# A change to a kernel

A Trainium2 kernel in raw Bass. Each change is traced through the code before it is run; then its result is given, and at the end why.

## The inputs

The reference program's inputs, by name, type and shape:

~~~text
x: float32 [128, 64, 384]
adj: float32 [128, 64, 64]
L0_gnn_W_left: float32 [2, 384, 384]
L0_gnn_W_right: float32 [2, 384, 384]
L0_gnn_W_lin: float32 [2, 384, 384]
L0_gnn_b_lin: float32 [2, 384]
L0_gnn_ln_a: float32 [2, 384]
L0_gnn_ln_b: float32 [2, 384]
L1_gnn_Wl: float32 [2, 384, 384]
L1_gnn_bl: float32 [2, 384]
L1_gnn_Ws: float32 [2, 384, 384]
L1_gnn_bs: float32 [2, 384]
L1_gnn_Wr: float32 [2, 384, 384]
L1_gnn_br: float32 [2, 384]
L1_gnn_ln_w: float32 [2, 384]
L1_gnn_ln_b: float32 [2, 384]
~~~

## The kernel

This version passes the check below. Parts that the changes do not touch are left out, as marked.

~~~python
import numpy as np
import concourse.bass as bass
from concourse import mybir
from contextlib import ExitStack
F32 = mybir.dt.float32
F32R = mybir.dt.float32r
ALU = mybir.AluOpType
ACT = mybir.ActivationFunctionType
AX = mybir.AxisListType
GRAPHS, NODES, D = 128, 64, 384
LAYERS = 2
P = 128
KC = D // P
GT = 4
GROUPS = GRAPHS * NODES // (GT * P)
PAIR = 2
STEPS = GROUPS // PAIR
INST = LAYERS * PAIR
# ... lines 19 to 34 left out
        for which, steps in (("body", (body, body)), ("last", (body, last))):
# ... lines 36 to 45 left out
        return self.done(name, step) + CREDIT
    def free(self, name, step):
        which = "last" if isinstance(step, int) and step == STEPS - 1 else "body"
        return (step + 1) * self.jobs + self.need[which, name]
def following(k):
    return divmod((k + 1) % INST, PAIR)
def as_f32(ap):
    return ap.bitcast(F32)
def flat(ap):
    return ap.rearrange("p t i -> p (t i)")
def identity(pool, ident, zeroed, made):
    pool.memset(ident[:, :], 0.0).then_inc(zeroed, 1)
    pool.wait_ge(zeroed, 1)
    pool.affine_select(out=ident[:, :], in_=ident[:, :], compare_op=ALU.not_equal, fill=1.0, base=0,
                       pattern=[[-1, P]], channel_multiplier=1).then_inc(made, 1)
class Core:
    def __init__(self, nc, ctx, next_weights):
        def sb(name, shape, dt=F32):
            return ctx.enter_context(nc.sbuf_tensor("core_" + name, shape, dt))
        def sem(name):
            return ctx.enter_context(nc.semaphore("core_" + name))
        self.ident = sb("ident", [P, P])
        self.W = [[[sb(f"w{l}{m}{s}", [P, KC, D], F32R) for s in range(2)] for m in range(3)] for l in range(LAYERS)]
        self.X = [sb(f"x{g}", [P, GT, D]) for g in range(PAIR)]
        self.O = [sb(f"o{g}", [P, GT, D]) for g in range(PAIR)]
        self.A = [sb(f"a{g}", [P, GT, P]) for g in range(PAIR)]
        self.bank = [ctx.enter_context(nc.psum_tensor(f"core_bank{i}", [P, 512], F32)) for i in range(RING)]
        self.upair = ctx.enter_context(nc.psum_tensor("core_u", [P, PAIR, 512], F32))
        self.ubank = [self.upair[:, i] for i in range(PAIR)]
        self.next_mats = [(next_weights[m][l], l, m) for l in range(LAYERS) for m in range(3)]
        self.next_w_in = [sem(f"next_w_in{m}") for m in range(len(self.next_mats))]
        self.next_w_hi, self.next_w_lo = sem("next_w_hi"), sem("next_w_lo")
        self.next_x_in, self.next_a_in = sem("next_x_in"), sem("next_a_in")
        self.stored = [sem(f"stored{g}") for g in range(PAIR)]
        self.all_stored = (STEPS + 1) * 16
def network0(nc, core, x, x_t, adj, adj_t, w_left, w_right, w_lin_t, b_lin, ln_a, ln_b, mid, out):
    LEAD = 2
    BLOCK = 32
    def plan():
        order = []
        for k in range(INST):
            l, g = divmod(k, PAIR)
            pl, pg = divmod((k - 1) % INST, PAIR)
            order += [("N", l, g, i) for i in range(LEAD)]
            order += [("C", pl, pg, t) for t in range(GT)]
            order += [("N", l, g, i) for i in range(LEAD, 2 * KC)]
            order += [("H", l, g, t) for t in range(GT)]
        return order
    jobs = Plan(plan(), plan(), [], skips=[("N", *divmod(k, PAIR), 0) for k in range(INST)])
    def combined(it, l, g):
        return it + (l * PAIR + g == INST - 1)
    SLOTS = 4
    ctx = ExitStack()
    with ctx:
        def sb(name, shape, dt=F32):
            return ctx.enter_context(nc.sbuf_tensor("n0_" + name, shape, dt))
        def sem(name):
            return ctx.enter_context(nc.semaphore("n0_" + name))
        ident, W, X, O, A, bank, ubank = core.ident, core.W, core.X, core.O, core.A, core.bank, core.ubank
        bias, gain, beta = (sb(n, [P, LAYERS, D]) for n in ("bias", "gain", "beta"))
        AT = [sb(f"at{g}", [P, GT, P]) for g in range(PAIR)]
        F = sb("f", [P, KC, GT * P])
        SM = [sb(f"sm{g}", [P, GT, 2, P]) for g in range(PAIR)]
        HT = [[sb(f"ht{g}{s}", [P, KC, GT * P], F32R) for s in range(2)] for g in range(PAIR)]
        N = [sb(f"n{s}", [P, KC, 2, GT * P], F32R) for s in range(2)]
        HB = sb("hb", [P, SLOTS, D])
        HL = [sb(f"hl{s}", [P, GT, HLW], F32R) for s in range(2)]
        UM = [sb(f"um{k}", [P, 2, 2, P]) for k in range(2)]
        E = sb("e", [P, GT, P])
        PR = [sb(f"p{s}", [P, GT, P], F32R) for s in range(2)]
        half, mhalf = sb("half", [P, GT]), sb("mhalf", [P, GT])
        ST, MV = sb("st", [P, GT, 6]), sb("mv", [P, GT, 2])
        WS, SD, FC = sb("ws", [P, GT]), sb("sd", [P, GT]), sb("fc", [P, GT])
        ST2, MV2, VE = sb("st2", [P, GT, 6]), sb("mv2", [P, GT, 2]), sb("ve", [P, GT])
        RS, NB = ([sb(f"{n}{g}", [P, GT]) for g in range(PAIR)] for n in ("rs", "nb"))
        scratch, scratch2 = sb("scratch", [P, 8]), sb("scratch2", [P, 4, GT])
# ... lines 122 to 128 stand in the diff
        x_in, a_in, x_free, a_free = ([sem(f"{n}{g}") for g in range(PAIR)] for n in ("x_in", "a_in", "x_free", "a_free"))
# ... lines 130 to 136 stand in the diff
        var_ready, sd_ready, o_ready, var2_ready, rs_ready, nb_ready, o_out = (
            sem(n) for n in ("var_ready", "sd_ready", "o_ready", "var2_ready", "rs_ready", "nb_ready", "o_out"))
        v_done = sem("v_done")
        w_in = [[sem(f"w_in{m}{k}") for k in range(KC)] for m in range(len(stage))]
        c_in, w_hi, w_lo, zeroed, made = (sem(n) for n in ("c_in", "w_hi", "w_lo", "zeroed", "made"))
        MADE = 6
        xg = x.rearrange("(g t p) d -> g p t d", p=P, t=GT)
        og = out.rearrange("(g t p) d -> g p t d", p=P, t=GT)
        yg = mid.rearrange("(g t p) d -> g p t d", p=P, t=GT)
        ybg = mid.rearrange("(g r i) (c q j) -> g q i c r j", r=GT * P // BLOCK, i=BLOCK, q=P // BLOCK, j=BLOCK)
        ag = adj.rearrange("(g t q) j i -> g q j t i", q=2, t=GT)
        atg = adj_t.rearrange("(g t q) i j -> g q i t j", q=2, t=GT)
        LEFT, RIGHT, LIN = range(3)
# ... lines 150 to 160 stand in the diff
        def _(sp):
            def weight(m, k):
                sp.dma_start(stage[m][:, k], mats[m][0][k * P:(k + 1) * P]).then_inc(w_in[m][k], 16)
            def next_weight(i):
                sp.dma_start(raw[(i + 2) % RAW][:, :, :], core.next_mats[i][0].rearrange("(k p) h -> p k h", p=P)).then_inc(core.next_w_in[i], 16)
            def blocks(dst, src, sem):
                for q in range(2):
                    own = slice(q * NODES, (q + 1) * NODES)
                    sp.dma_start(dst[own, :, own], src[q]).then_inc(sem, 16)
            def load_x_t(step, g, c):
                sp.dma_start(F[:, c], x_t[step * PAIR + g][:, c]).then_inc(xt_in[c], 16)
            def load_x(step, g):
                sp.dma_start(X[g][:, :, :], xg[step * PAIR + g]).then_inc(x_in[g], 16)
            def store(step, g):
                sp.wait_ge(o_out, step * PAIR + g + 1)
                sp.dma_start(og[step * PAIR + g], O[g][:, :, :]).then_inc(stored[g], 16)
            for k in range(KC):
                load_x_t(0, 0, k)
                weight(0, k)
            for m in range(1, HEAD_MATS):
                for k in range(KC):
                    weight(m, k)
            sp.wait_ge(made, MADE)
            blocks(A[0], ag[0], a_in[0])
            blocks(AT[0], atg[0], a_in[0])
            for c in range(KC):
                sp.wait_ge(xt_lo, c + 1)
                load_x_t(0, 1, c)
            for l in range(LAYERS):
                for dst, src in ((bias, b_lin), (gain, ln_a), (beta, ln_b)):
                    sp.dma_start(dst[:, l], src[l].partition_broadcast(P)).then_inc(c_in, 16)
            for m in range(HEAD_MATS, len(mats)):
                for k in range(KC):
                    weight(m, k)
            blocks(A[1], ag[1], a_in[1])
            blocks(AT[1], atg[1], a_in[1])
            for g in range(PAIR):
                load_x(0, g)
            for i in range(2):
                sp.wait_ge(w_lo, (i + 3) * KC)
                next_weight(i)
# ... lines 202 to 209 stand in the diff
                sp.wait_ge(a_free[1], it + 1)
                blocks(A[1], ag[(it + 1) * PAIR + 1], a_in[1])
                turn(it, 0)
                turn(it, 1)
                sp.wait_ge(p_done, it * (2 * INST) + 2 * INST)
                blocks(AT[0], atg[(it + 1) * PAIR], a_in[0])
                for c in range(KC):
                    sp.wait_ge(t_lo, (it * PAIR + 1) * KC + c + 1)
                    load_x_t(it + 1, 0, c)
                for c in range(KC):
                    sp.wait_ge(xt_lo, (it * PAIR + 2) * KC + c + 1)
                    load_x_t(it + 1, 1, c)
                sp.wait_ge(x_free[0], it + 1)
                load_x(it + 1, 0)
                sp.wait_ge(p_done, it * (2 * INST) + 2 * INST + 2)
                blocks(AT[1], atg[(it + 1) * PAIR + 1], a_in[1])
                store(it, 0)
                sp.wait_ge(x_free[1], it + 1)
                load_x(it + 1, 1)
                store(it, 1)
            with sp.Fori(0, STEPS - 1, 1) as it:
                step(it)
            sp.wait_ge(a_free[0], STEPS)
            blocks(A[0], atg[0], core.next_a_in)
            for g in range(PAIR):
                turn(STEPS - 1, g)
            sp.wait_ge(xt_made, STEPS * PAIR * KC)
            for i in range(2, RAW):
                next_weight(i)
            for i in range(RAW, len(core.next_mats)):
                sp.wait_ge(core.next_w_lo, i - RAW + 1)
                next_weight(i)
            sp.wait_ge(x_free[0], STEPS)
            sp.wait_ge(stored[0], 2 * 16)
            sp.dma_start(X[0][:, :, :], og[0]).then_inc(core.next_x_in, 16)
            store(STEPS - 1, 0)
        @block.tensor
        def _(pe):
            pe.wait_ge(made, 1)
            for _ in range(WARM):
                pe.transpose(ubank[0][:, 0:P], ident[:, :], ident[:, :])
            pe.wait_ge(bank_full, jobs.ahead)
            def start(name, it):
                pe.wait_ge(drained, jobs.free(name, it))
                return bank[jobs.bank_of[name]]
            def weight_ready(l, g, kind, k=KC - 1):
                if g == 0:
                    pe.wait_ge(w_lo, (l * HEAD_MATS + kind) * KC + k + 1)
            def project_scores(it, l, g, i, absent=0):
                side, c = i // KC, i % KC
                ps = start(("N", l, g, i), it)
                for k in range(KC):
                    if i == 0:
                        if l == 0:
                            pe.wait_ge(xt_lo, (it * PAIR + g) * KC + k + 1)
                        else:
                            pe.wait_ge(t_lo, (it * PAIR + g) * KC + k + 1)
                    if c == 0:
                        weight_ready(l, g, side, k)
                    for j, (a, b) in enumerate(TERMS):
                        last = pe.matmul(ps[:, :], lhsT=W[l][side][a][:, k, c * P:(c + 1) * P],
                                         rhs=HT[g][b][:, k, :], start=(k == 0 and j == 0), stop=(k == KC - 1 and j == 2))
                last.then_inc(bank_full, 1 + absent)
            def scores(it, l, g):
                n = it * INST + (l * PAIR + g)
                pe.wait_ge(drained, jobs.drained(("N", l, g, 2 * KC - 1), it))
                for k in range(2):
                    pe.wait_ge(u_masked, n * 2 + (k + 1))
                    for t in range(2):
                        cols = slice((2 * k + t) * P, (2 * k + t + 1) * P)
                        for c in range(KC):
                            for j, (a, b) in enumerate(TERMS):
                                last = pe.matmul(ubank[k][:, t * 2 * P:(t + 1) * 2 * P], lhsT=HT[g][a][:, c, cols],
                                                 rhs=N[b][:, c, :, cols], start=(c == 0 and j == 0), stop=(c == KC - 1 and j == 2))
                    last.then_inc(u_full, 1)
            def project(it, l, g, t, absent=0):
                ps = start(("H", l, g, t), it)
                if t == 0:
                    weight_ready(l, g, LIN)
                for c in range(KC):
                    for j, (a, b) in enumerate(TERMS):
                        last = pe.matmul(ps[:, 0:D], lhsT=HT[g][a][:, c, t * P:(t + 1) * P],
                                         rhs=W[l][2][b][:, c, :], start=(c == 0 and j == 0), stop=(c == KC - 1 and j == 2))
                last.then_inc(bank_full, 1 + absent)
            def combine(it, l, g):
                n = it * INST + (l * PAIR + g)
                for t in range(GT):
                    ps = start(("C", l, g, t), combined(it, l, g))
                    pe.wait_ge(p_lo, n * 2 + (t // 2 + 1 + 2))
                    pe.wait_ge(hl_lo, n * GT + (t + 1 + SLOTS))
                    for j, (a, b) in enumerate(TERMS):
                        last = pe.matmul(ps[:, 0:HLW], lhsT=PR[a][:, t, :], rhs=HL[b][:, t, :], start=(j == 0), stop=(j == 2))
                    last.then_inc(bank_full, 1)
            def body(it, first=False, last=False):
                for k in range(INST):
                    l, g = divmod(k, PAIR)
                    none_before = first and k == 0
                    for i in range(LEAD):
                        project_scores(it, l, g, i, GT if none_before and i == LEAD - 1 else 0)
                    if not none_before:
                        combine(it if k else it - 1, *divmod((k - 1) % INST, PAIR))
                    for i in range(LEAD, 2 * KC):
                        project_scores(it, l, g, i)
                    project(it, l, g, 0)
                    project(it, l, g, 1)
                    scores(it, l, g)
                    project(it, l, g, 2)
                    project(it, l, g, 3, LEAD if last and k == INST - 1 else 0)
            body(0, first=True)
            with pe.Fori(1, STEPS - 1, 1) as it:
                body(it)
            body(STEPS - 1, last=True)
            combine(STEPS - 1, LAYERS - 1, PAIR - 1)
        @block.scalar
        def _(act):
            def split_weight(m, k):
                _, l, kind = mats[m]
                act.wait_ge(w_in[m][k], 16)
                act.activation(W[l][kind][0][:, k, :], stage[m][:, k], ACT.Copy).then_inc(w_hi, 1)
            def next_weight(i):
                _, l, m = core.next_mats[i]
                last_use = ("N", l, 1, (m + 1) * KC - 1) if m < LIN else ("H", l, 1, GT - 1)
                act.wait_ge(bank_full, jobs.done(last_use, STEPS - 1))
                act.wait_ge(core.next_w_in[i], 16)
                act.activation(W[l][m][0][:, :, :], raw[(i + 2) % RAW][:, :, :], ACT.Copy).then_inc(core.next_w_hi, 1)
            def split_x(it, g, c):
                if not (isinstance(it, int) and it == 0):
                    act.wait_ge(bank_full, jobs.done(("H", LAYERS - 1, g, GT - 1), it - 1))
                act.wait_ge(xt_in[c], (it * PAIR + g + 1) * 16)
                act.activation(HT[g][0][:, c, :], F[:, c, :], ACT.Copy).then_inc(ht_hi, 1)
            def split_t(it, l, g):
                act.wait_ge(bank_full, jobs.done(("H", l - 1, g, GT - 1), it))
                for c in range(KC):
                    act.wait_ge(xt_made, (it * PAIR + g) * KC + c + 1)
                    act.activation(HT[g][0][:, c, :], F[:, c, :], ACT.Relu).then_inc(ht_hi, 1)
            def split_n(it, l, g, which):
                for i in which:
# ... lines 347 to 355 stand in the diff
                n = it * INST + (l * PAIR + g)
                for k in range(2):
                    act.wait_ge(p_done, n * 2 + (k + 1 + 2))
                    act.activation(PR[0][:, 2 * k:2 * k + 2, :], E[:, 2 * k:2 * k + 2, :], ACT.Copy).then_inc(p_hi, 1)
            def split_h(it, l, g, t):
                act.wait_ge(drained, jobs.drained(("H", l, g, t), it))
                act.activation(HL[0][:, t, 0:D], HB[:, t % SLOTS, :], ACT.Copy).then_inc(hl_hi, 1)
            def normalise(it, g):
                act.wait_ge(nb_ready, it * PAIR + (g + 1))
                for t in range(GT):
                    ins = act.activation(O[g][:, t, :], O[g][:, t, :], ACT.Identity, bias=NB[g][:, t:t + 1], scale=RS[g][:, t:t + 1])
                ins.then_inc(o_out, 1)
            def body(it, first=False, last=False):
                for k in range(INST):
                    l, g = divmod(k, PAIR)
                    nl, ng = following(k)
                    if k == 0:
                        for c in range(KC):
                            split_x(it, ng, c)
                    split_n(it, l, g, range(0, LEAD))
                    if k == INST - 1 and not last:
                        for c in range(KC):
                            split_x(it + 1, ng, c)
# ... lines 379 to 395 stand in the diff
                    if k == 0 and first:
                        for m in range(HEAD_MATS, len(mats)):
                            for c in range(KC):
                                split_weight(m, c)
                    if last and k >= PAIR:
                        next_weight(4 * (k - PAIR))
                        next_weight(4 * (k - PAIR) + 1)
            for c in range(KC):
                split_x(0, 0, c)
                split_weight(0, c)
            for m in range(1, HEAD_MATS):
                for c in range(KC):
                    split_weight(m, c)
            body(0, first=True)
            with act.Fori(1, STEPS - 1, 1) as it:
                body(it)
            body(STEPS - 1, last=True)
            normalise(STEPS - 1, 0)
        @block.gpsimd
        def _(pool):
            identity(pool, ident, zeroed, made)
            for g in range(PAIR):
                pool.memset(A[g][:, :, :], 0.0).then_inc(made, 1)
                pool.memset(AT[g][:, :, :], 0.0).then_inc(made, 1)
            pool.memset(half[:, :], 0.5).then_inc(p_done, 2)
            pool.memset(scratch2[:, :, :], 0.0).then_inc(u_added, 2)
            pool.memset(mhalf[:, :], -0.5).then_inc(made, 1)
            pool.wait_ge(made, MADE)
            pool.memset(as_f32(HL[1][:, :, D:HLW]), 0.0).then_inc(p_lo, 2)
            pool.memset(as_f32(HL[0][:, :, D:HLW]), 1.0).then_inc(hl_lo, SLOTS)
            def next_weight(i):
                _, l, m = core.next_mats[i]
                pool.wait_ge(core.next_w_hi, i + 1)
                pool.tensor_tensor(W[l][m][1][:, :, :], raw[(i + 2) % RAW][:, :, :],
                                   as_f32(W[l][m][0][:, :, :]), ALU.subtract).then_inc(core.next_w_lo, 1)
            def carry_wait(k):
                pool.tensor_tensor(scratch2[:, k, :], half[:, :], half[:, :], ALU.mult)
            def split_x(it, g, c):
                pool.wait_ge(ht_hi, (it * INST + g) * KC + (c + 1))
                pool.tensor_tensor(HT[g][1][:, c, :], F[:, c, :], as_f32(HT[g][0][:, c, :]), ALU.subtract).then_inc(xt_lo, 1)
            def masks(it, g):
                first = isinstance(it, int) and it == 0 and g == 0
                if not first:
                    pool.wait_ge(u_masked, it * (2 * INST) + (2 * (PAIR + g + 1 - INST) + 2))
                pool.wait_ge(a_in[g], (it + 1) * 64)
                carry_wait(g)
                pool.affine_select(out=SM[g][:, :, 1, :], in_=A[g][:, :, :], compare_op=ALU.is_gt, fill=0.0, base=0,
                                   pattern=[[0, GT], [1, P]], channel_multiplier=-1)
                pool.affine_select(out=SM[g][:, :, 0, :], in_=AT[g][:, :, :], compare_op=ALU.is_ge, fill=0.0, base=0,
                                   pattern=[[0, GT], [-1, P]], channel_multiplier=1).then_inc(a_free[g], 1)
            def add_scores(it, l, g):
                n = it * INST + (l * PAIR + g)
                pool.wait_ge(p_lo, n * 2 + 2)
                for k in range(2):
                    pool.wait_ge(u_masked, n * 2 + (k + 1 + 2))
                    pool.tensor_tensor(E[:, 2 * k:2 * k + 2, :], UM[k][:, :, 0, :], UM[k][:, :, 1, :], ALU.add).then_inc(u_added, 1)
            def mask_exp(it, l, g):
                n = it * INST + (l * PAIR + g)
                for k in range(2):
                    pool.wait_ge(e_done, n * 2 + (k + 1))
                    pool.tensor_tensor(E[:, 2 * k:2 * k + 2, :], E[:, 2 * k:2 * k + 2, :], AT[g][:, 2 * k:2 * k + 2, :],
                                       ALU.mult).then_inc(p_done, 1)
            def split_p(it, l, g):
                n = it * INST + (l * PAIR + g)
                for k in range(2):
                    pool.wait_ge(p_hi, n * 2 + (k + 1))
                    pool.tensor_tensor(PR[1][:, 2 * k:2 * k + 2, :], E[:, 2 * k:2 * k + 2, :],
                                       as_f32(PR[0][:, 2 * k:2 * k + 2, :]), ALU.subtract).then_inc(p_lo, 1)
            def split_h(it, l, g, t):
                pool.wait_ge(hl_hi, (it * INST + (l * PAIR + g)) * GT + (t + 1))
                pool.tensor_tensor(HL[1][:, t, 0:D], HB[:, t % SLOTS, :], as_f32(HL[0][:, t, 0:D]), ALU.subtract).then_inc(hl_lo, 1)
            def deviation(it, l, g):
                pool.wait_ge(var_ready, it * INST + (l * PAIR + g + 1))
                pool.tensor_tensor(SD[:, :], MV[:, :, 1], half[:, :], ALU.pow).then_inc(sd_ready, 1)
            def final_deviation(it, g):
                pool.wait_ge(var2_ready, it * PAIR + (g + 1))
                pool.tensor_tensor(RS[g][:, :], VE[:, :], mhalf[:, :], ALU.pow).then_inc(rs_ready, 1)
            def body(it, first=False, last=False):
                for k in range(INST):
                    l, g = divmod(k, PAIR)
                    nl, ng = following(k)
                    if not nl and not (k and last):
                        for c in range(KC):
                            split_x(it + (k == INST - 1), ng, c)
                    if k or not first:
                        deviation(it if k else it - 1, *divmod((k - 1) % INST, PAIR))
                    split_h(it, l, g, 0)
                    split_h(it, l, g, 1)
                    add_scores(it, l, g)
                    mask_exp(it, l, g)
                    split_p(it, l, g)
                    split_h(it, l, g, 2)
                    split_h(it, l, g, 3)
                    if k == 0 and not first:
                        final_deviation(it - 1, 1)
                    if k == 0:
                        masks(it, 1)
                    if k == INST - 1:
                        final_deviation(it, 0)
                        if not last:
                            masks(it + 1, 0)
                    if last and k >= PAIR:
                        next_weight(4 * (k - PAIR))
                        next_weight(4 * (k - PAIR) + 1)
            for c in range(KC):
                split_x(0, 0, c)
            masks(0, 0)
            body(0, first=True)
            with pool.Fori(1, STEPS - 1, 1) as it:
                body(it)
            body(STEPS - 1, last=True)
            deviation(STEPS - 1, LAYERS - 1, PAIR - 1)
        V_STATISTICS, V_FINISH, V_RESIDUAL = 3 * GT - 1, 2, 4 * GT - 1
        V_STEPS = INST * (V_STATISTICS + V_FINISH) + PAIR * V_RESIDUAL
        @block.vector
        def _(dve):
            def split_weight(m, k):
                _, l, kind = mats[m]
                dve.wait_ge(w_hi, m * KC + k + 1)
                dve.tensor_tensor(W[l][kind][1][:, k, :], stage[m][:, k], as_f32(W[l][kind][0][:, k, :]), ALU.subtract).then_inc(w_lo, 1)
            def next_weight(i):
                _, l, m = core.next_mats[i]
                dve.wait_ge(core.next_w_hi, i + 1)
                dve.tensor_tensor(W[l][m][1][:, :, :], raw[(i + 2) % RAW][:, :, :],
                                  as_f32(W[l][m][0][:, :, :]), ALU.subtract)
            dve.memset(scratch[:, 0:1], 0.0).then_inc(drained, CREDIT + jobs.ahead)
            dve.memset(scratch[:, 1:2], 0.0).then_inc(u_masked, 2)
            for g in range(PAIR):
                dve.memset(scratch[:, 2 + g:3 + g], 0.0).then_inc(stored[g], 16)
            dve.memset(scratch[:, 4:5], 0.0).then_inc(v_done, V_STATISTICS + V_FINISH + V_RESIDUAL)
            dve.memset(scratch[:, 5:6], 0.0).then_inc(bank_full, jobs.ahead)
            count = [0]
            def step(ins):
                count[0] += 1
                ins.then_inc(v_done, 1)
                return count[0]
            def own(it, k):
                dve.wait_ge(v_done, it * V_STEPS + k)
            def full(name, it):
# ... lines 535 to 547 stand in the diff
                    hi, lo = as_f32(HT[g][0][:, c, :]), HT[g][1][:, c, :]
                    dve.scalar_tensor_tensor(lo, F[:, c, :], 0.0, hi, ALU.max, ALU.subtract).then_inc(t_lo, 1)
            def split_n(it, l, g, i, absent=0):
                ps = full(("N", l, g, i), it)
                dve.wait_ge(n_hi, (it * INST + (l * PAIR + g)) * (2 * KC) + (i + 1))
                dve.tensor_tensor(N[1][:, i % KC, i // KC, :], ps[:, :], as_f32(N[0][:, i % KC, i // KC, :]),
                                  ALU.subtract).then_inc(drained, 1 + absent)
            def mask_scores(it, l, g, part):
                n = it * INST + (l * PAIR + g)
                if 0 in part:
                    dve.wait_ge(u_added, n * 2 + 2)
                    if l == 0:
                        dve.wait_ge(a_free[g], it + 1)
                for k in part:
                    dve.wait_ge(u_full, n * 2 + (k + 1))
                    dve.tensor_tensor(UM[k][:, :, :, :].rearrange("p t s i -> p (t s i)"), ubank[k][:, :],
                                      SM[g][:, 2 * k:2 * k + 2, :, :].rearrange("p t s i -> p (t s i)"),
                                      ALU.mult).then_inc(u_masked, 1)
            def add_bias(it, l, g, t, absent=0):
                ps = full(("H", l, g, t), it)
                dve.wait_ge(hl_lo, (it * INST + (l * PAIR + g)) * GT + (t + 1))
                dve.tensor_tensor(HB[:, t % SLOTS, :], ps[:, 0:D], bias[:, l, :], ALU.add).then_inc(drained, 1 + absent)
            def statistics(now, it, l, g):
                if l == 0:
                    dve.wait_ge(stored[g], it * 16 + 16)
                for t0 in range(0, GT, 2):
                    pair = (t0, t0 + 1)
                    ps = {t: bank[jobs.bank_of["C", l, g, t]] for t in pair}
                    a = {}
                    for t in pair:
                        s = step(dve.bn_stats(ST[:, t, :], full(("C", l, g, t), combined(it, l, g))[:, 0:D]))
                    own(now, s)
                    for t in pair:
                        step(dve.tensor_scalar(WS[:, t:t + 1], ps[t][:, D:D + 1], 1e-10, 1e-3, ALU.add, ALU.mult))
                    for t in pair:
                        ins = dve.bn_aggr(MV[:, t, :], ST[:, t, :])
                        if t == GT - 1:
                            ins.then_inc(var_ready, 1)
                        else:
                            a[t] = step(ins)
                    for t in pair:
                        if t == GT - 1:
                            dve.wait_ge(var_ready, it * INST + (l * PAIR + g + 1))
                        else:
                            own(now, a[t])
                        dve.scalar_tensor_tensor(O[g][:, t, :], ps[t][:, 0:D], MV[:, t, 0:1], gain[:, l, :],
                                                 ALU.subtract, ALU.mult).then_inc(drained, 1)
            def factors(now, it, l, g):
                dve.wait_ge(sd_ready, it * INST + (l * PAIR + g + 1))
                own(now, step(dve.scalar_tensor_tensor(FC[:, :], SD[:, :], float(np.sqrt(D / (D - 1.0))), WS[:, :], ALU.mult, ALU.add)))
                own(now, step(dve.reciprocal(FC[:, :], FC[:, :])))
                dve.wait_ge(drained, jobs.drained(("C", l, g, GT - 1), combined(it, l, g)))
            def scale(l, g, tiles):
                s = {}
                for t in tiles:
                    ins = dve.scalar_tensor_tensor(O[g][:, t, :], O[g][:, t, :], FC[:, t:t + 1], beta[:, l, :], ALU.mult, ALU.add)
                    if l == LAYERS - 1:
                        s[t] = step(ins)
                    else:
                        ins.then_inc(o_ready, 1)
                return s
            def residual(now, it, g, s):
                dve.wait_ge(x_in[g], (it + 1) * 16)
                for t in range(GT):
                    own(now, s[t])
                    ins = dve.scalar_tensor_tensor(O[g][:, t, :], O[g][:, t, :], 0.0, X[g][:, t, :], ALU.max, ALU.add)
                    if t == GT - 1:
                        ins.then_inc(x_free[g], 1)
                    else:
                        s[t] = step(ins)
                return s
            def final_statistics(now, it, g, s):
                for t in range(GT):
                    if t == GT - 1:
                        dve.wait_ge(x_free[g], it + 1)
                    else:
                        own(now, s[t])
                    s[t] = step(dve.bn_stats(ST2[:, t, :], O[g][:, t, :]))
# ... lines 626 to 634 left out
            def body(it, first=False, last=False):
                count[0] = V_STATISTICS + V_FINISH + V_RESIDUAL if first else 0
                for k in range(INST):
                    l, g = divmod(k, PAIR)
                    nl, ng = following(k)
# ... lines 640 to 664 left out
                    if nl:
                        turn(it, nl, ng)
                    mask_scores(it, l, g, range(1, 2))
                    if nl:
                        split_t(it, nl, ng)
# ... lines 670 to 691 left out
def network1(nc, core, x, adj_t, b_upper, b_self, b_lower, ln_w, ln_b, out):
    UPPER, LOWER, SELF = range(3)
    def plan():
        order = []
        for k in range(INST):
            l, g = divmod(k, PAIR)
            nl, ng = following(k)
            head = [("T", nl, ng, c) for c in range(KC)]
            rows = [[("R", l, g, (t, m)) for m in (UPPER, LOWER, SELF)] for t in range(GT)]
            order += rows[0] + rows[1] + rows[2] + rows[3][:1]
            order += head if nl else []
            order += rows[3][1:]
# ... lines 704 to 707 left out
    BLOCK = 32
    SLOTS = 4
    ctx = ExitStack()
    with ctx:
        def sb(name, shape, dt=F32):
            return ctx.enter_context(nc.sbuf_tensor("n1_" + name, shape, dt))
        def sem(name):
            return ctx.enter_context(nc.semaphore("n1_" + name))
        ident, W, X, O, A, bank = core.ident, core.W, core.X, core.O, core.A, core.bank
# ... lines 717 to 721 left out
        XB = sb("xb", [P, KC, GT * P])
# ... lines 723 to 739 left out
        bank_full = sem("bank_full")
        drained = sem("drained")
        x_in, a_in = [core.next_x_in, sem("x_in1")], [core.next_a_in, sem("a_in1")]
        xb_in, xt_made, xt_lo = sem("xb_in"), sem("xt_made"), sem("xt_lo")
        x_free, a_free, stored = ([sem(f"{n}{g}") for g in range(PAIR)] for n in ("x_free", "a_free", "stored"))
        ht_hi, u_parts, hlo_done, u_full, z_done, et_full = (
            sem(n) for n in ("ht_hi", "u_parts", "hlo_done", "u_full", "z_done", "et_full"))
        em_done, es_done, dg_done, p_hi, p_lo = (
            sem(n) for n in ("em_done", "es_done", "dg_done", "p_hi", "p_lo"))
        hl_hi, hl_lo = sem("hl_hi"), sem("hl_lo")
        var_ready, sd_ready, o_ready, var2_ready, rs_ready, nb_ready, o_out = (
            sem(n) for n in ("var_ready", "sd_ready", "o_ready", "var2_ready", "rs_ready", "nb_ready", "o_out"))
        nm_ready, dev_done = sem("nm_ready"), sem("dev_done")
        mx_done, bias_ready, den_done = (sem(n) for n in ("mx_done", "bias_ready", "den_done"))
        v_done = sem("v_done")
        c_in, made = sem("c_in"), sem("made")
        identr_made, cross_made = sem("identr_made"), sem("cross_made")
# ... lines 757 to 761 left out
        xbg = x.rearrange("(g r i) (c q j) -> g q i c r j", r=GT * P // BLOCK, i=BLOCK, q=P // BLOCK, j=BLOCK)
        XB_DMAS = P // BLOCK
        block = ctx.enter_context(nc.Block())
        @block.sync
        def _(sp):
# ... lines 767 to 772 left out
            def load_xb(step, g):
                for q in range(XB_DMAS):
                    rows = XB[q * BLOCK:(q + 1) * BLOCK, :, :].rearrange("i c (r j) -> i c r j", j=BLOCK)
                    sp.dma_start(rows, xbg[step * PAIR + g][q]).then_inc(xb_in, 16)
            def store(step, g):
                sp.wait_ge(o_out, step * PAIR + g + 2)
                sp.dma_start(og[step * PAIR + g], O[g][:, :, :]).then_inc(stored[g], 16)
# ... lines 780 to 790 left out
            sp.dma_start(xg[GROUPS - 1], O[1][:, :, :]).then_inc(stored[1], 16)
            with sp.Fori(0, STEPS - 1, 1) as it:
                sp.wait_ge(xt_made, (it * PAIR + 2) * KC)
# ... lines 794 to 797 left out
                sp.wait_ge(xt_made, (it * PAIR + 3) * KC)
# ... lines 799 to 811 left out
        def _(pe):
# ... lines 813 to 816 left out
            def head(it, l, g):
                pe.wait_ge(o_ready, it * PAIR + g + 1)
                for c in range(KC):
                    ps = start(("T", l, g, c), it)
                    for t in range(GT):
                        last = pe.transpose(ps[:, t * P:(t + 1) * P], O[g][:, t, c * P:(c + 1) * P], ident[:, :])
                    last.then_inc(bank_full, 1)
            def score_parts(it, l, g):
                pe.wait_ge(em_done, it * INST + (l * PAIR + g + 1))
                for c in range(KC):
# ... lines 827 to 830 left out
                    for t in range(GT):
                        cols = slice(t * P, (t + 1) * P)
# ... lines 833 to 835 left out
            def scores(it, l, g):
                pe.wait_ge(hlo_done, it * INST + (l * PAIR + g + 1))
                for b in range(GT // BT):
                    tiles = slice(b * BT, (b + 1) * BT)
# ... lines 840 to 897 left out
            for c in range(KC):
                for t in range(GT):
                    last = pe.transpose(bank[c][:, t * P:(t + 1) * P], X[0][:, t, c * P:(c + 1) * P], ident[:, :])
                last.then_inc(xt_made, 1)
# ... lines 902 to 907 left out
        def _(act):
            act.activation(identr[:, :], ident[:, :], ACT.Copy).then_inc(identr_made, 1)
            def split_x(it, g, first=False):
                if not first:
                    act.wait_ge(bank_full, jobs.done(("R", LAYERS - 1, g, (GT - 1, SELF)), it - 1))
                for c in range(KC):
                    act.wait_ge(xt_made, (it * PAIR + g) * KC + c + 1)
# ... lines 915 to 921 left out
            def copy_hlo(it, l, g):
                act.wait_ge(u_parts, it * INST + (l * PAIR + g + 1))
                for q in range(2):
                    own = slice(q * NODES, (q + 1) * NODES)
                    ins = act.activation(HLO[own, :, own], low[own, :, own], ACT.Copy)
                ins.then_inc(hlo_done, 1)
            def exps(it, l, g):
                n = it * INST + (l * PAIR + g)
                act.wait_ge(es_done, n + 1)
                act.wait_ge(bias_ready, n + 1)
                for t in range(GT):
                    ins = act.activation(E[:, t, :], high[:, t], ACT.Exp, scale=TEMPER, bias=NT[:, t:t + 1],
                                         accum_out=Z[g][:, t:t + 1])
                ins.then_inc(z_done, 1)
            def deviations(it, l, g):
                act.wait_ge(nm_ready, it * INST + (l * PAIR + g + 1))
                for t in range(GT):
                    ins = act.activation(HS[:, t, :], O[g][:, t, :], ACT.Square, bias=NM[:, t:t + 1], scale=1.0,
# ... lines 940 to 950 left out
            def normalise(it, g):
                act.wait_ge(nb_ready, it * PAIR + (g + 2))
                for t in range(GT):
                    ins = act.activation(O[g][:, t, :], O[g][:, t, :], ACT.Identity, bias=NB[g][:, t:t + 1], scale=RS[g][:, t:t + 1])
                ins.then_inc(o_out, 1)
            def body(it, first=False, last=False):
                for k in range(INST):
# ... lines 958 to 974 left out
                    if on:
                        exps(*ahead)
# ... lines 977 to 983 left out
            exps(0, 0, 0)
# ... lines 985 to 1067 left out
        def _(dve):
# ... lines 1069 to 1086 left out
            def turn_x(it, g, first=False):
                m = it * PAIR + g
                dve.wait_ge(xb_in, m * (XB_DMAS * 16))
                if not first:
                    dve.wait_ge(xt_lo, (m - 1) * KC)
                for c in range(KC):
                    dve.transpose(XT[g][:, c, :], XB[:, c, :]).then_inc(xt_made, 1)
# ... lines 1094 to 1127 left out
            def sums(it, l, g):
# ... lines 1129 to 1133 left out
                for t in range(GT):
                    ps = full(("C", l, g, t), it)
                    step(dve.tensor_scalar(SS[:, t:t + 1], ps[:, D:D + 1], DG[:, t:t + 1], None, ALU.add))
                    dve.scalar_tensor_tensor(O[g][:, t, :], HS[:, t, :], DG[:, t:t + 1], ps[:, 0:D],
# ... lines 1138 to 1148 left out
            def centre(l, g, tiles):
                for t in tiles:
                    ins = dve.scalar_tensor_tensor(O[g][:, t, :], O[g][:, t, :], NM[:, t:t + 1], gain[:, l, :],
# ... lines 1152 to 1154 left out
            def scale(now, it, l, g, tiles):
# ... lines 1156 to 1159 left out
                for t in tiles:
                    ins = dve.scalar_tensor_tensor(O[g][:, t, :], O[g][:, t, :], FC[:, t:t + 1], beta[:, l, :], ALU.mult, ALU.add)
# ... lines 1162 to 1166 left out
            def residual(now, it, g, tiles, s):
# ... lines 1168 to 1170 left out
                for t in tiles:
                    if not carried:
                        own(now, s[t])
                    ins = dve.scalar_tensor_tensor(O[g][:, t, :], O[g][:, t, :], 0.0, X[g][:, t, :], ALU.max, ALU.add)
# ... lines 1175 to 1178 left out
            def final_statistics(now, it, g, s):
                for t in range(GT):
# ... lines 1181 to 1184 left out
                    s[t] = step(dve.bn_stats(ST2[:, t, :], O[g][:, t, :]))
# ... lines 1186 to 1264 left out
            for t in range(GT):
                ins = dve.tensor_scalar(O[1][:, t, :], O[1][:, t, :], RS[1][:, t:t + 1], NB[1][:, t:t + 1], ALU.mult, ALU.add)
# ... lines 1267 to 1277 left out
def kernel(**inputs):
# ... lines 1279 to 1282 left out
    rows = np.asarray(inputs["x"]).reshape(GROUPS, GT * P, KC, P)
    laid = {"x": np.asarray(inputs["x"]).reshape(GRAPHS * NODES, D),
            "x_t": rows.transpose(0, 3, 2, 1),
# ... lines 1286 to 1294 left out
    mid = nc.dram_tensor("mid", (PAIR * GT * P, D), F32, kind="Internal").ap()
# ... lines 1296 to 1298 left out
~~~

## The check

Each version is built for the chip and then run in the instruction-level simulator with its race detector on. The run must end, and the outputs must be finite and agree with the reference within bounds. A version can fail by a data race, a semaphore race, a deadlock, NaN or inf, wrong values, a read of memory that it has not written, or a refusal by the build. The simulator fills memory that was never written with NaN and refuses most reads of bytes that still belong to an earlier tile. The race detector takes semaphore waits and drains, with what follows from them, as order. Queue order serves between TensorE's matmuls and transposes, except in the row-tile case below; on another engine it does not order a compute instruction's write after an earlier compute instruction's read, whatever the distance. It also counts as data races, when nothing orders them, two engines on one PSUM bank and 32-partition quadrant, reads included; two matmuls from different row tiles of one tiling mode into one bank and quadrant; and two Pool instructions in which different Q7 cores both read or both write the same 16 partitions, the cores being counted from each operand's start partition. A wait on an engine's compute instruction covers its earlier compute instructions. Most reads of SBUF or PSUM bytes last written under another tensor's name are refused, padding included.

## Change 1, to the kernel above

~~~diff
--- before.py
+++ after.py
@@ -122,7 +122,7 @@
         RAW = 4
         staging = sb("staging", [P, RAW * KC * D])
         raw = [staging[:, i * KC * D:(i + 1) * KC * D].rearrange("p (k h) -> p k h", k=KC) for i in range(RAW)]
-        XB = staging[:, 0:KC * GT * P].rearrange("p (c n) -> p c n", c=KC)
+        XB = staging[:, 0:KC * GT * P].rearrange("p (h c n) -> p h c n", h=2, c=KC)
         stage = [r[:, :, :] for r in raw] + [o[:, 0:KC, :] for o in O]
         bank_full = sem("bank_full")
         drained = sem("drained")
@@ -130,7 +130,7 @@
         xt_in, xt_lo = [sem(f"xt_in{c}") for c in range(KC)], sem("xt_lo")
         stored = core.stored
         ht_hi, n_hi = sem("ht_hi"), sem("n_hi")
-        y_out, xb_in, xt_made, t_lo = sem("y_out"), sem("xb_in"), sem("xt_made"), sem("t_lo")
+        y_out, xb_in, xt_made, t_lo = [sem(f"y_out{h}") for h in range(2)], sem("xb_in"), sem("xt_made"), sem("t_lo")
         u_full, u_masked, u_added = sem("u_full"), sem("u_masked"), sem("u_added")
         e_done, p_done, p_hi, p_lo = sem("e_done"), sem("p_done"), sem("p_hi"), sem("p_lo")
         hl_hi, hl_lo = sem("hl_hi"), sem("hl_lo")
@@ -150,11 +150,12 @@
         mats = [(w[l], l, kind) for l in range(LAYERS) for kind, w in ((LEFT, w_left), (RIGHT, w_right), (LIN, w_lin_t))]
         HEAD_MATS = len(mats) // LAYERS
         WARM = 18
-        def load_blocks(engine, it, g, part):
-            engine.wait_ge(y_out, (it * PAIR + g + 1) * (GT * 16))
+        def load_blocks(engine, it, g, pair, part):
+            engine.wait_ge(y_out[pair], (it * PAIR + g + 1) * 32)
+            r = slice(pair * (2 * P // BLOCK), (pair + 1) * (2 * P // BLOCK))
             for q in part:
-                rows = XB[q * BLOCK:(q + 1) * BLOCK, :, :].rearrange("i c (r j) -> i c r j", j=BLOCK)
-                engine.dma_start(rows, ybg[g][q]).then_inc(xb_in, 16)
+                rows = XB[q * BLOCK:(q + 1) * BLOCK, pair].rearrange("i c (r j) -> i c r j", j=BLOCK)
+                engine.dma_start(rows, ybg[g][q][:, :, r]).then_inc(xb_in, 16)
         QUARTERS = P // BLOCK
         block = ctx.enter_context(nc.Block())
         @block.sync
@@ -202,8 +203,9 @@
             def turn(it, g):
                 for t in range(GT):
                     sp.wait_ge(o_ready, (it * PAIR + g) * GT + (t + 1))
-                    sp.dma_start(yg[g][:, t], O[g][:, t, :]).then_inc(y_out, 16)
-                load_blocks(sp, it, g, range(0, QUARTERS // 2))
+                    sp.dma_start(yg[g][:, t], O[g][:, t, :]).then_inc(y_out[t // 2], 16)
+                load_blocks(sp, it, g, 0, range(QUARTERS))
+                load_blocks(sp, it, g, 1, range(0, QUARTERS // 2))
             def step(it):
                 sp.wait_ge(a_free[0], it + 1)
                 blocks(A[0], ag[(it + 1) * PAIR], a_in[0])
@@ -347,9 +349,9 @@
                     name = ("N", l, g, i)
                     act.wait_ge(bank_full, jobs.done(name, it))
                     act.activation(N[0][:, i % KC, i // KC, :], bank[jobs.bank_of[name]][:, :], ACT.Copy).then_inc(n_hi, 1)
-            def exps(it, l, g):
-                n = it * INST + (l * PAIR + g)
-                for k in range(2):
+            def exps(it, l, g, part):
+                n = it * INST + (l * PAIR + g)
+                for k in part:
                     act.wait_ge(u_added, n * 2 + (k + 1 + 2))
                     act.activation(E[:, 2 * k:2 * k + 2, :], E[:, 2 * k:2 * k + 2, :], ACT.Exp, scale=TEMPER).then_inc(e_done, 1)
             def split_p(it, l, g):
@@ -379,17 +381,18 @@
                     if k < PAIR and not first:
                         normalise(it - 1, k)
                     split_n(it, l, g, range(LEAD, 2 * KC))
+                    if nl:
+                        act.wait_ge(xt_made, (it * PAIR + ng) * KC)
+                        load_blocks(act, it, ng, 1, range(QUARTERS // 2, QUARTERS))
                     split_h(it, l, g, 0)
                     split_h(it, l, g, 1)
-                    if nl:
-                        act.wait_ge(xt_made, (it * PAIR + ng) * KC)
-                        load_blocks(act, it, ng, range(QUARTERS // 2, QUARTERS))
                     if last and k == INST - 1:
                         next_weight(2)
                         next_weight(3)
-                    exps(it, l, g)
+                    exps(it, l, g, range(0, 1))
                     if nl:
                         split_t(it, nl, ng)
+                    exps(it, l, g, range(1, 2))
                     split_p(it, l, g)
                     split_h(it, l, g, 2)
                     split_h(it, l, g, 3)
@@ -535,13 +538,13 @@
                 dve.wait_ge(bank_full, jobs.done(name, it))
                 return bank[jobs.bank_of[name]]
             def turn(it, l, g):
-                dve.wait_ge(xb_in, (it * PAIR + g + 1) * (QUARTERS * 16))
+                dve.wait_ge(xb_in, (it * PAIR + g + 1) * (2 * QUARTERS * 16))
                 if g == 0:
                     dve.wait_ge(xt_lo, (it * PAIR + 2) * KC)
                 else:
                     dve.wait_ge(t_lo, (it * PAIR + g) * KC)
                 for c in range(KC):
-                    dve.transpose(F[:, c, :], XB[:, c, :]).then_inc(xt_made, 1)
+                    dve.transpose(F[:, c, :].rearrange("p (h n) -> p h n", h=2), XB[:, :, c, :]).then_inc(xt_made, 1)
             def split_t(it, l, g):
                 for c in range(KC):
                     dve.wait_ge(ht_hi, (it * INST + (l * PAIR + g)) * KC + (c + 1))
~~~

### Trace

1. The diff, hunk by hunk.
   - XB becomes a [P, h=2, c=3, n=256] view of `staging[:, 0:1536]`.
   - `y_out` becomes two semaphores.
   - `load_blocks` takes a pair, waits on `y_out[pair]`, fills `XB[.., pair]` and slices r of `ybg`.
   - `sp.turn` splits the y_out increments and issues 4+2 block loads.
   - `exps` takes a part.
   - The scalar body moves its block loads ahead of `split_h` 0 and 1, and puts `split_t` between the two exps parts.
   - `dve.turn` waits for twice the xb_in count and transposes through 3-D views.

2. Does the new view hold the right data? GT*P/BLOCK = 16 values of r, and `2 * P // BLOCK` = 8, so pair 0 takes r 0..7 and pair 1 takes 8..15. Since t covers 128 rows of mid, t = 0,1 are rows 0..255, which is r 0..7. `XB[q*32:.., pair]` is [32,3,256] and rearranges to [32,3,8,32]; `ybg[g][q][:, :, r]` is i,c,r,j = [32,3,8,32]. The shapes agree. Dim 0 carries the partitions, and the later SBUF dims stay within the row: floats 0..767 or 768..1535.

3. Does the transpose put it back in order? Output `F[:, c, :]` splits into h and n with index h*256+n; input `XB[:, :, c, :]` has strides 768 and 1. Both are [128,2,256]. With n = r*32+j, h*256+n is the old column. Each 256 is eight whole 32-blocks, so no 32x32 block crosses the gap. Both operands are fp32 SBUF tensors starting at partition 0. The Trainium skill gives engine operands up to 4-D patterns and the DVE transpose as 32×32 blocks SBUF to SBUF; it does not say whether the builder's `transpose` takes a 3-D pattern. A residual doubt remains there, with no printed line refusing it.

4. Counts. Each turn increments `y_out[0]` twice by 16 (t = 0,1) and `y_out[1]` likewise. For m = it*PAIR+g the wait is (m+1)*32: 32 on the first turn, 64 on the second, 512 on the last (m = 15). xb_in gets 4 + 2 + 2 = 8 DMAs, or 128, per turn; `(2 * QUARTERS * 16)` = 128, so the waits run 128, 256, up to 2048. Every wait needs the full sum, so partial completions of two DMAs cannot stand in for one: no DMA of turn m+1 may increment early, provided step 5 holds.

5. Can a load of turn m+1 overwrite XB while DVE still reads turn m? The scalar loads keep `act.wait_ge(xt_made, (it * PAIR + ng) * KC)`, now ahead of the moved call. The sync engine now loads quarters 2 and 3 of half 0 without that wait. It has, however, waited on `o_ready` of turn m+1. Layer 0's `scale` of group 0 serves the turn at k=1, and that of group 1 the turn at k=2. The DVE stream thus has turn(it,0) at k=1, then scale for g=1, then turn(it,1); the g=0 scale of the next trip comes after that. C of instance k-1 is planned in instance k, which agrees with this order. A wait on DVE's later increment covers its earlier transposes. This closes all six sync loads.

6. Could mid be rewritten while a block load reads it? The store `yg[g][:, t]` of trip it+1 waits on its own o_ready, after DVE's turn(it,g), which waited for all eight loads. Within a turn, half 0 reads only rows 0..255, which `y_out[0]` reports landed at 32; t = 2,3 stores may still be moving, but they touch rows 256..511.

7. First use: XB overlies raw[0] and part of raw[1], staging for the first weights. Sync waits `w_lo` for 3*KC and 4*KC before `next_weight(0)` and `next_weight(1)`, ahead of any turn, so those stages have been read. The scalar loads follow through `y_out[1]`, whose stores sync issued after those waits. At the end, `sp.wait_ge(xt_made, STEPS * PAIR * KC)` still guards the rewrite of raw[0] and raw[1].

8. Does the moved scalar wait close a cycle? At k=1, scalar now stops for `y_out[1]` before `split_h(0)`. Pool then stops in its own `split_h(0)` on hl_hi. The o_ready chain is C(0,0) on PE, statistics, var_ready, pool `deviation`, sd_ready, factors, scale. Pool's `deviation` stands ahead of its `split_h`. C(0,0) needs p_lo and hl_lo of instance 0, whose scalar halves are already done. `add_bias` of instance n waits `n * GT + t + 1`; hl_lo starts at SLOTS = 4, so it needs instance n-1 only.

9. PE in the same window: `scores` part k waits `u_masked` at n*2+k+1, and the initial 2 makes that the previous instance's. `mask_scores` part 0 waits `u_added` n*2+2, also the previous instance's. Its call is among the left-out lines, but the printed `range(1, 2)` after `turn` leaves only part 0 for elsewhere. No printed wait makes scale depend on current `split_h`. The same holds at k=2; k=0 and k=3 have nl = 0 and load nothing.

10. Could stores hold it? `statistics` at layer 0 waits `stored[g]`, hence `normalise(it-1, k)`. That call precedes the moved block on scalar. Sync's `store(it,1)` waits for normalise at k=1 of the next trip, again ahead of the load.

11. The exps split: part 0 waits u_added n*2+3, from pool's first add, fed by mask part 0. Then `split_t` waits xt_made; DVE's turn needs the scalar loads, already issued, and the sync loads. DVE then runs mask part 1 before its `split_t`, which waits ht_hi from scalar. Part 1 of exps waits n*2+4, from pool's second add, which needs that mask. Pool has both adds ahead of `mask_exp`. No circle appears, and e_done still rises in the order 0, 1.

12. Other hazards of the move. `split_t` still waits for H of layer l-1 on PE before rewriting `HT[g][0]`, and DVE's turn waits xt_lo or t_lo before reusing F. `split_h` keeps its `drained` wait, and `split_p` stays after both exps. One extra semaphore makes about 61 here plus 12 in core, below the 256 on the NeuronCore, of which some are reserved. The Trainium skill does not say a maximum semaphore value; 2048 is the highest new one.

13. Weighing: the riskiest new access is sync's write of quarters 2 and 3 of half 0 without an xt_made wait, closed by `sp.wait_ge(o_ready, ...)`. The 3-D transpose operand and the left-out DVE body are the remaining doubts. The forecast is a pass.

Verdict before the run: it passes the check (chance of passing: 83 in 100).

### Result

The version passed the check. It also gave the right result on a Trainium2 chip.

## Why change 1 passed

A near version failed with a semaphore race:

~~~text
SemaphoreRace: SP (I-158) waits for semaphore $128 n0_y_out >= 32, which can be met by SP (I-140) (incremented it to 16), SP (I-144) (incremented it to 32) and also by SP (I-148) (incremented it to 48), SP (I-152) (incremented it to 64): on hardware the wait may pass after either.
~~~

From that version to this one:

~~~diff
--- before.py
+++ after.py
@@ -131,5 +131,5 @@
         stored = core.stored
         ht_hi, n_hi = sem("ht_hi"), sem("n_hi")
-        y_out, xb_in, xt_made, t_lo = sem("y_out"), sem("xb_in"), sem("xt_made"), sem("t_lo")
+        y_out, xb_in, xt_made, t_lo = [sem(f"y_out{h}") for h in range(2)], sem("xb_in"), sem("xt_made"), sem("t_lo")
         u_full, u_masked, u_added = sem("u_full"), sem("u_masked"), sem("u_added")
         e_done, p_done, p_hi, p_lo = sem("e_done"), sem("p_done"), sem("p_hi"), sem("p_lo")
@@ -152,5 +152,5 @@
         WARM = 18
         def load_blocks(engine, it, g, pair, part):
-            engine.wait_ge(y_out, (it * PAIR + g) * (GT * 16) + (pair + 1) * 32)
+            engine.wait_ge(y_out[pair], (it * PAIR + g + 1) * 32)
             r = slice(pair * (2 * P // BLOCK), (pair + 1) * (2 * P // BLOCK))
             for q in part:
@@ -204,5 +204,5 @@
                 for t in range(GT):
                     sp.wait_ge(o_ready, (it * PAIR + g) * GT + (t + 1))
-                    sp.dma_start(yg[g][:, t], O[g][:, t, :]).then_inc(y_out, 16)
+                    sp.dma_start(yg[g][:, t], O[g][:, t, :]).then_inc(y_out[t // 2], 16)
                 load_blocks(sp, it, g, 0, range(QUARTERS))
                 load_blocks(sp, it, g, 1, range(0, QUARTERS // 2))
~~~

The place where this could most easily have broken is the half-0 block load. Sync issues all four `yg[g][:, t]` stores and only then `load_blocks(sp, it, g, 0, range(QUARTERS))`, so stores t = 2, 3 may still be in flight when the load needs t = 0, 1 landed.

The near version counted all four on one semaphore and waited for 32 of an eventual 64. Its message names that wait, `n0_y_out >= 32`, met by I-140 and I-144 "and also by" I-148 and I-152. The Trainium skill's DMA page gives the rule: a DMA's up to 16 engines finish independently, so two DMAs in flight on one semaphore can fill each other's count. On a chip the load could then read rows of `mid` that had not landed (near version: chip not run).

Here `.then_inc(y_out[t // 2], 16)` gives each half its own semaphore, and `engine.wait_ge(y_out[pair], (it * PAIR + g + 1) * 32)` asks for everything issued so far: 32 on the first turn, 512 on the last. Stores of the next turn wait on `o_ready`, which DVE raises after its transposes, and those wait for all 8 loads (128 on `xb_in`). No later increment can stand in.

The trace in hindsight. The forecast was right. Step 4 decided it: two 16s per turn on each semaphore, with waits of 32, 64, up to 512, each needing the full sum; steps 5 and 6 supply the order between turns. Recounted: 16 groups, 8 loads per turn, 2048 on `xb_in` at the end, 61 plus 12 semaphores. The pass settles step 3's doubt: the builder takes the 3-D transpose operand, and the chip run gave right values. Step 9 said that it rested on left-out DVE lines; steps 5, 8 and 10 also lean on the unprinted calls of scale and statistics.

To carry over. When a change waits for only the first of several DMAs already issued, check that the later ones increment a different semaphore or are ordered after the ones the wait counts; otherwise a partial count on a shared one does not say which DMA has landed.
